# A change to a kernel

A Trainium2 kernel in raw Bass. Each change is traced through the code before it is run; then its result is given, and at the end why.

## The inputs

From the reference program:

~~~python
kernel_name = 'mk_gnn_resnorm_d2_gnn_r32_c5f608'
~~~

The reference program's inputs, by name, type and shape:

~~~text
x: float32 [10000, 512]
src: int32 [5000]
dst: int32 [5000]
edge_attr_512: float32 [5000, 512]
L0_gnn_W: float32 [512, 512]
L0_gnn_b: float32 [512]
L1_gnn_Wq: float32 [512, 512]
L1_gnn_bq: float32 [512]
L1_gnn_Wr: float32 [512, 1536]
L1_gnn_br: float32 [512]
L1_gnn_Wk: float32 [512, 512]
L1_gnn_bk: float32 [512]
L1_gnn_Wv: float32 [512, 512]
L1_gnn_bv: float32 [512]
L1_gnn_Wo: float32 [512, 512]
L1_gnn_bo: float32 [512]
L1_gnn_gamma: float32 [512]
L1_gnn_beta: float32 [512]
~~~

## The kernel

This version passes the check below. Parts that the changes do not touch are left out, as marked.

~~~python
from contextlib import ExitStack
import concourse.bass as bass
from concourse import mybir
F32 = mybir.dt.float32
F32R = mybir.dt.float32r
BF16 = mybir.dt.bfloat16
I32 = mybir.dt.int32
ALU = mybir.AluOpType
ACT = mybir.ActivationFunctionType
AX = mybir.AxisListType
P = 128
N = 10000
E = 5000
D = 512
H = 8
K = D // P
NT = -(-N // P)
NP = NT * P
ET = -(-E // P)
EP = ET * P
BE = 2 * P
NB = EP // BE
# ... lines 23 to 27 left out
WR_EDGE, W0, WR_SRC, WR_DST, WQ, WK, WV, WO = range(8)
# ... lines 29 to 31 left out
HOMES = 12
def wait(eng, sem, count):
    if isinstance(count, int) and count <= 0:
        return
    eng.wait_ge(sem, count)
def wait_alone(eng, sem, count, passed):
    eng.wait_ge(sem, count)
    eng.sem_inc(passed, 1)
def landed(j, s, k, ring):
# ... lines 41 to 47 stand in the diff
    bounds = [head, end] if split is None else [head, split, end]
    for first, last in zip(bounds, bounds[1:]):
# ... lines 50 to 56 stand in the diff
    to = g.x1_homes[i % HOMES][:, 0:n * D].rearrange("p (t d) -> p t d", t=n)
    nc.sync.dma_start(to, g.x1_table[4 * i * P:(4 * i + n) * P, :].rearrange("(t p) d -> p t d", p=P)).then_inc((g.node_in + g.x1_out)[i % HOMES], 16)
class Shared:
    pass
def gnn_kernel(nc, x, dst_in, src_in, eid_in, ea, weights, br, bv, rows, out):
    g = Shared()
    g.x, g.dst_in, g.src_in, g.eid_in, g.ea, g.weights = x, dst_in, src_in, eid_in, ea, weights
    g.br, g.bv, g.rows, g.out = br, bv, rows, out
# ... lines 65 to 71 left out
    g.edge_part = dram("edge_part", [NB, P, K * BE], F32)
    g.sum_table = dram("sum_table", [EP + P, D], F32)
    g.x1_table = dram("x1_table", [NP, D], F32)
    g.coef_table = dram("coef_table", [NB, H, 2 * BE], F32)
    g.msg_table = dram("msg_table", [EP + P, D], F32)
    with ExitStack() as whole:
        def sem(name, ctx=whole):
            return ctx.enter_context(nc.semaphore(name))
# ... lines 80 to 86 left out
        g.node_in = [sem(f"node_rows_in{s}") for s in range(8)]
# ... lines 88 to 90 left out
            g.w_hi = sb(weights_only, "w_hi", [P, NW, K * D], F32R)
            g.w_lo = sb(weights_only, "w_lo", [P, NW, K * D], F32R)
# ... lines 93 to 96 left out
        g.ident = sb(whole, "ident", [P, P])
        g.ones = sb(whole, "ones", [P, P])
# ... lines 99 to 102 left out
        g.edge_idx = sb(whole, "edge_idx", [P, ET, 4], I32)
        g.is_last = sb(whole, "is_last", [P, ET])
        g.br_col = sb(whole, "br_col", [P, K])
        g.bv_col = sb(whole, "bv_col", [P, K])
# ... lines 107 to 111 left out
        def w(half, slot, k, lo=0, n=D):
            return half[:, slot, k * D + lo:k * D + lo + n]
        def product(pe, to, left, right, first, last):
            pe.matmul(to, left[0], right[1], start=first, stop=False)
            pe.matmul(to, left[1], right[0], start=False, stop=False)
            return pe.matmul(to, left[0], right[0], start=False, stop=last)
# ... lines 118 to 124 left out
        g.acc_x = sb(whole, "acc_x", [P, D])
        g.acc_xx = sb(whole, "acc_xx", [P, D])
        g.sum_y = sb(whole, "sum_y", [P, D])
        g.sum_xx = sb(whole, "sum_xx", [P, D])
# ... lines 129 to 132 left out
    sb, sem = g.sb, g.sem
# ... lines 134 to 336 left out
def aggregate_stage(nc, g):
    sb, sem = g.sb, g.sem
    R = 4
    with ExitStack() as ctx:
        ea_rows = sb(ctx, "ea_rows", [P, R, D])
        x_rows = sb(ctx, "x_rows", [P, R, D])
        scaled = sb(ctx, "scaled_rows", [P, 2, D])
        dinv_src = sb(ctx, "dinv_src", [P, R, 1])
# ... lines 345 to 348 left out
        carry = sb(ctx, "count_carry", [ET, 1])
        deg = sb(ctx, "dst_degree", [P, 4, ET])
        ea_hi = sb(ctx, "ea_hi", [P, 2, K, BE], F32R)
        ea_lo = sb(ctx, "ea_lo", [P, 2, K, BE], F32R)
        run = sb(ctx, "run", [P, R, K, P])
        sums = sb(ctx, "sums", [P, 2, D])
        part = sb(ctx, "part", [P, K, BE])
        w_stage = sb(ctx, "w_stage_later", [P, 2, WH])
# ... lines 357 to 363 stand in the diff
        g.row_out = row_out
        r_mm, part_ok, part_out = sem("edge_part_in_psum"), sem("edge_part_ready"), sem("edge_part_out")
        deg_step = sem("dst_degree_step")
        RUNS, ENDS, CARRIED, CARRY_TURNED, COUNTED, TURNED, DEGREES, ROOTS, DINV_DST = 2, 4, 5, 6, 7, 8, 9, 10, 11
        w_in = [sem(f"weights_in{s}") for s in range(2)]
        w_hi_ok, w_lo_ok = sem("later_weights_high"), sem("later_weights_low")
        def by_k(row):
            return row.rearrange("p (k e) -> p k e", k=K)
        with nc.Block() as block:
            @block.gpsimd
            def _(pool):
                def rows_of(table, to, t, i):
                    at = bass.IndirectOffsetOnAxis(ap=g.edge_idx[:, t, i:i + 1], axis=0)
                    return nc.gpsimd.indirect_dma_start(out=to, out_offset=None, in_=table, in_offset=at)
# ... lines 378 to 385 left out
            def _(act):
                act.wait_ge(deg_step, DEGREES)
                nc.scalar.activation(deg[:, 1, :], deg[:, 0, :], ACT.Sqrt).then_inc(deg_step, 1)
                def step(j, s, on):
# ... lines 390 to 520 left out
def node_stage(nc, g):
    sb, sem = g.sb, g.sem
    with ExitStack() as ctx:
        RX = 8
        RS = 4
# ... lines 526 to 542 left out
        ps_t, ps_o = ps[0:2], ps[4:8]
        b_in, b_ok = g.const_in, sem("node_b_ok")
        x_in, rn_in = g.node_in, g.sum_in
        agg_ok = sem("node_agg_ok")
        turned, hi_ok, lo_ok, mm_ok = (sem(n) for n in ("node_turned", "node_high", "node_low", "node_product"))
# ... lines 548 to 554 left out
        with nc.Block() as block:
# ... lines 556 to 652 left out
            def _(pe):
                pe.wait_ge(b_ok, 4)
                def step(j, s, on):
# ... lines 656 to 665 left out
                    if on(3):
# ... lines 667 to 669 left out
                        for k in range(K):
                            tr = pe.transpose(ps_t[h][:, k * P:(k + 1) * P], gr[:, h, k * P:(k + 1) * P], g.ident[:])
                        tr.then_inc(turned, 1)
                sweep(pe, NT, 5, 8, 8, step)
def edge_stage(nc, g):
    sb, sem = g.sb, g.sem
    SN = 4
    with ExitStack() as ctx:
        idx = sb(ctx, "edge_gather_idx", [P, 2, 2], I32)
        idx2 = sb(ctx, "edge_gather_idx2", [P, 2, 1], I32)
        rows = sb(ctx, "edge_rows", [P, 2, 2, D])
        again = sb(ctx, "dst_rows_again", [P, 2, D])
        part = sb(ctx, "part_in", [P, 2, K, BE])
        vt = sb(ctx, "v_turned", [P, 2, K, BE])
        coef = sb(ctx, "coef_all", [P, K, 2, BE])
        carry = sb(ctx, "carry", [P, K])
        q_rows = sb(ctx, "q_rows", [P, 2, D])
        k_rows = sb(ctx, "k_rows", [P, 2, D])
        score = sb(ctx, "score", [P, 2, H])
# ... lines 689 to 692 left out
        expo = sb(ctx, "expo", [H, 2, BE])
        both = sb(ctx, "dst_rows_and_msg", [P, 2, D])
        node = sb(ctx, "node_rows", [P, SN, D])
        bq_row = sb(ctx, "bq_row", [P, D])
        bk_row = sb(ctx, "bk_row", [P, D])
        ps = g.banks(ctx, "pse")
        ps_r, ps_qk, ps_t, ps_o = ps[0:2], ps[2:4], ps[4:6], ps[6:8]
        def scores(b):
            bank = ps_t[1] if isinstance(b, int) and b == NB - 1 else ps_o[1]
            return bank[0:H, 0:BE]
        xt = [h[:, W0, :].rearrange("p (o k e) -> p o k e", o=2, k=K) for h in (g.w_hi, g.w_lo)]
        rt = [h[:, WR_EDGE, 0:K * BE].rearrange("p (k e) -> p k e", k=K) for h in (g.w_hi, g.w_lo)]
        st = [h[:, WR_EDGE, K * BE:].rearrange("p (k e) -> p k e", k=K) for h in (g.w_hi, g.w_lo)]
        def two(banks):
            return [b[:].rearrange("p (m e) -> p m e", m=2) for b in banks]
        const_in, init_ok = g.const_in, sem("edge_init")
        idx_ok, again_idx = sem("edge_idx_ok"), sem("again_idx_ok")
        rows_in = [sem(f"rows_in{s}") for s in range(2)]
        again_in = [sem(f"again_in{s}") for s in range(2)]
        part_in = [sem(f"part_and_starts_in{s}") for s in range(2)]
        turned, x_hi, x_lo = sem("x_turned"), sem("x_high"), sem("x_low")
        r_mm, r_sum, r_hi, r_lo = sem("r_product"), sem("r_summed"), sem("r_high"), sem("r_low")
        q_mm, q_ok, k_mm, k_ok = sem("q_product"), sem("q_rows_ok"), sem("k_product"), sem("k_rows_ok")
        v_mm, v_ok = sem("v_product"), sem("v_ok")
        qk_ok, score_ok, a_t = sem("qk_multiplied"), sem("score_ok"), sem("score_turned")
        gap_ok, exp_ok, cp_ok = sem("gaps_ok"), sem("exp_ok"), sem("coef_ok")
        cp_out, coef_in = sem("coef_stored"), sem("coef_in")
        mul_ok, scan_ok, s_hi, s_lo = sem("v_weighted"), sem("v_summed"), sem("sum_high"), sem("sum_low")
        o_mm, u_ok, m_added, uu_ok, uu_added, xx_ok, xx_added = (sem(n) for n in (
            "o_product", "dst_rows_and_msg_ok", "msg_added", "sums_squared", "sum_squares_added", "dst_rows_squared", "dst_squares_added"))
        u_out = [sem(f"dst_rows_and_msg_out{s}") for s in range(2)]
        g.u_out = u_out
        node_in = sem("node_in")
# ... lines 726 to 731 stand in the diff
            return LAST if isinstance(i, int) and i == NT - 1 else P
        with nc.Block() as block:
            @block.sync
            def _(sp):
                sp.dma_start(bq_row[:], g.rows[1:2, :].to_broadcast([P, D])).then_inc(const_in, 16)
                sp.dma_start(bk_row[:], g.rows[2:3, :].to_broadcast([P, D])).then_inc(const_in, 16)
                def step(j, s, on):
                    if on(4):
                        for q in range(2):
                            sp.wait_ge(u_ok, 2 * (j - 4) + q + 1)
                            sp.dma_start(g.msg_table[bass.ds((j - 4) * BE + q * P, P), :], both[:, q, :]).then_inc(u_out[q], 16)
                    if on(0):
                        if isinstance(j, int) and j == 0:
                            for q in range(2):
                                sp.wait_ge(rows_in[q], 32)
# ... lines 747 to 749 left out
                        sp.dma_start(goes_b[:, s, :], g.goes_row[0:1, bass.ds(j * BE, BE)].to_broadcast([H, BE])).then_inc(part_in[s], 16)
                    if on(2):
                        wait(sp, scan_ok, K * (j - 2))
                        sp.wait_ge(cp_ok, j - 1)
                        c = g.coef_table[bass.ds(j - 2, 1), :, :].rearrange("b h n -> (b h) n")
                        sp.dma_start(c, expo[:].rearrange("h c e -> h (c e)")).then_inc(cp_out, 16)
                        sp.wait_ge(cp_out, 16 * (j - 2) + 16)
                        for half in range(2):
                            of = c.rearrange("(k two) n -> two k n", two=2)[half:half + 1, :, :]
                            sp.dma_start(coef[half * 64:(half + 1) * 64, :, :, :].rearrange("p k c e -> p k (c e)"),
                                         of.to_broadcast([64, K, 2 * BE])).then_inc(coef_in, 16)
                    if on(1):
                        wait(sp, sq_added, SN * (j - 1))
                        for q in range(SN):
                            i = (j - 1) * SN + q
# ... lines 765 to 779 stand in the diff
            @block.gpsimd
            def _(pool):
                nc.gpsimd.memset(carry[:], 0.0).then_inc(init_ok, 1)
                nc.gpsimd.memset(top[:, :, 0:1], 0.0).then_inc(init_ok, 1)
                nc.gpsimd.memset(total[:, :, 0:1], 0.0).then_inc(init_ok, 1)
                def gather(j, q):
                    t = 2 * j + q
                    if not (isinstance(j, int) and j == 0):
                        pool.wait_ge(turned, 4 * (j - 1) + 3 + q)
                    nc.gpsimd.tensor_copy(idx[:, q, 0:1], g.edge_idx[:, bass.ds(t, 1), 1]).then_inc(idx_ok, 1)
                    nc.gpsimd.tensor_copy(idx[:, q, 1:2], g.edge_idx[:, bass.ds(t, 1), 3]).then_inc(idx_ok, 1)
                    wait_alone(pool, idx_ok, 2 * t + 2, g.passed)
# ... lines 792 to 811 stand in the diff
                    if on(4):
                        for q in range(2):
                            t = 2 * (j - 4) + q
                            pool.wait_ge(xx_ok, t + 1)
                            wait(pool, xx_added, t)
                            nc.gpsimd.tensor_tensor(g.sum_xx[:], g.sum_xx[:], again[:, q, :], ALU.add).then_inc(xx_added, 1)
                    if on(3):
                        for q in range(2):
                            t = 2 * (j - 3) + q
                            wait(pool, xx_added, t - 1)
                            nc.gpsimd.tensor_copy(idx2[:, q, :], g.edge_idx[:, bass.ds(t, 1), 3]).then_inc(again_idx, 1)
# ... lines 823 to 829 stand in the diff
                    if not (isinstance(j, int) and j == 0):
                        act.wait_ge(r_mm, j) if o == 0 else act.wait_ge(q_mm, 2 * j)
                    for q in range(2):
                        act.wait_ge(turned, 4 * j + 2 * o + q + 1)
                        nc.scalar.copy(xt[0][:, o, :, q * P:(q + 1) * P], ps_t[q][:].rearrange("p (k e) -> p k e", k=K)).then_inc(x_hi, 1)
                def step(j, s, on):
                    if on(4):
                        for q in range(2):
                            t = 2 * (j - 4) + q
                            act.wait_ge(m_added, t + 1)
                            nc.scalar.activation(ps_o[q][:], both[:, q, :], ACT.Square).then_inc(uu_ok, 1)
                            nc.scalar.activation(again[:, q, :], again[:, q, :], ACT.Square).then_inc(xx_ok, 1)
                    if on(3):
                        act.wait_ge(scan_ok, K * (j - 3) + K)
                        wait(act, o_mm, 2 * (j - 3))
                        nc.scalar.copy(st[0], vt[:, (s - 3) % 2, :, :]).then_inc(s_hi, 1)
                    if on(0):
                        high(j, 0)
                    if on(1):
                        act.wait_ge(r_sum, 2 * j)
                        nc.scalar.copy(rt[0], part[:, (s - 1) % 2, :, :]).then_inc(r_hi, 1)
                    if on(2):
                        act.wait_ge(gap_ok, j - 1)
# ... lines 853 to 860 stand in the diff
                    if on(0):
                        high(j, 1)
                    if on(1):
                        act.wait_ge(v_mm, j)
# ... lines 865 to 871 stand in the diff
                dve.wait_ge(const_in, 80)
                dve.wait_ge(init_ok, 3)
                def low(j, o):
                    for q in range(2):
                        dve.wait_ge(x_hi, 4 * j + 2 * o + q + 1)
                        v.tensor_tensor(xt[1][:, o, :, q * P:(q + 1) * P], ps_t[q][:].rearrange("p (k e) -> p k e", k=K),
                                        xt[0][:, o, :, q * P:(q + 1) * P].bitcast(F32), ALU.subtract).then_inc(x_lo, 1)
                def maxima(b, s):
                    dve.wait_ge(a_t, b + 1)
                    dve.wait_ge(part_in[s], 2 * landed(b, s, 0, 2))
                    m, st0 = top[:, s, :], start_b[:]
                    v.tensor_scalar(st0, goes_b[:, s, :], 1.0, -START, ALU.subtract, ALU.mult).then_inc(mine, 1)
                    dve.wait_ge(mine, MINE * b + 1)
                    v.tensor_tensor_scan(m[:, 1:], st0, scores(b), m[:, 0:1], ALU.add, ALU.max).then_inc(mine, 1)
                    dve.wait_ge(mine, MINE * b + 2)
                    wait(dve, cp_out, 16 * b)
                    v.tensor_copy(top[:, 1 - s, 0:1], m[:, BE:BE + 1])
                    v.tensor_tensor(expo[:, 0, :], m[:, 0:BE], st0, ALU.add).then_inc(mine, 1)
                    dve.wait_ge(mine, MINE * b + 3)
                    v.tensor_tensor(expo[:, 0, :], expo[:, 0, :], m[:, 1:], ALU.subtract)
                    v.tensor_tensor(expo[:, 1, :], scores(b), m[:, 1:], ALU.subtract).then_inc(gap_ok, 1)
                def coefficients(b, s):
                    z = total[:, s, :]
                    dve.wait_ge(exp_ok, b + 1)
                    v.tensor_tensor_scan(z[:, 1:], expo[:, 0, :], expo[:, 1, :], z[:, 0:1], ALU.mult, ALU.add).then_inc(mine, 1)
                    dve.wait_ge(mine, MINE * b + 4)
                    v.tensor_copy(total[:, 1 - s, 0:1], z[:, BE:BE + 1])
                    v.tensor_tensor(expo[:, 0, :], expo[:, 0, :], z[:, 0:BE], ALU.mult)
# ... lines 900 to 930 stand in the diff
                            last = g.is_last[:, bass.ds(t, 1)]
                            dve.wait_ge(o_mm, t + 1)
                            dve.wait_ge(again_in[q], 16 * (j - 4) + 16)
                            wait(dve, u_out[q], 16 * (j - 4))
                            wait(dve, uu_ok, t - 1)
                            v.scalar_tensor_tensor(both[:, q, :], ps_o[q][:], last, again[:, q, :], ALU.mult, ALU.add).then_inc(u_ok, 1)
                            wait(dve, m_added, t)
# ... lines 938 to 947 stand in the diff
                            t = 2 * (j - 4) + q
                            wait(dve, uu_added, t)
                            dve.wait_ge(uu_ok, t + 1)
# ... lines 951 to 991 stand in the diff
                    for q in range(2):
                        i = 4 * j + 2 * o + q
                        pe.wait_ge(rows_in[q], 32 * j + 32)
                        wait(pe, x_lo, i - 1)
                        for k in range(K):
                            tr = pe.transpose(ps_t[q][:, k * P:(k + 1) * P], rows[:, q, o, k * P:(k + 1) * P], g.ident[:])
                        tr.then_inc(turned, 1)
                def by_columns(slots, parts, ms):
                    n = len(slots) * K
                    for m in ms:
                        for i in range(n):
                            slot, k = slots[i // K], i % K
                            mm = g.product(pe, two(ps_r)[m // 2][:, m % 2, :], [g.w(h, slot, k, m * P, P) for h in (g.w_hi, g.w_lo)],
                                           parts(i // K, k), i == 0, i == n - 1)
                    return mm
                def by_rows(to, left, slot):
# ... lines 1008 to 1060 stand in the diff
    RY = 8
    RM = 8
    AHEAD = 6
    PAIR, NORM = 8, 11
    with ExitStack() as ctx:
        more = sb(ctx, "fin_x1_more", [P, HOMES - 8, K * D])
        consts = sb(ctx, "fin_consts", [P, 3, K])
# ... lines 1068 to 1080 left out
        bias = sb(ctx, "fin_bias", [P, RM, 1])
        ps = g.banks(ctx, "psf")
        g.x1_homes = g.x1_homes + [more[:, i, :] for i in range(HOMES - 8)]
        scale = ps[1]
# ... lines 1085 to 1100 left out
        u_ok, sums_ok, tot_ok, var_ok, std_ok, spread_ok, wide_ok, coef_ok = (sem(n) for n in (
            "fin_x_copied", "fin_sums", "fin_totals", "fin_var_ok", "fin_std", "fin_spread_ok", "fin_wide", "fin_coef"))
        u_in = g.sum_in + g.ea_in
        x_in = g.node_in + g.x1_out
# ... lines 1105 to 1165 left out
                def copy(j):
                    i = j // 4
                    act.wait_ge(x_in[i % HOMES], x_before[i % HOMES] + 16 * (i // HOMES + 1))
                    wait(act, sum_ok, j - R + 1)
                    nc.scalar.copy(u(j), x1(j)).then_inc(u_ok, 1)
# ... lines 1171 to 1248 left out
    def padded(rows, n, fill=0):
        to = np.full((n,) + rows.shape[1:], fill, rows.dtype)
# ... lines 1251 to 1272 left out
~~~

## The check

Each version is built for the chip and then run in the instruction-level simulator with its race detector on. The run must end, and the outputs must be finite and agree with the reference within bounds. A version can fail by a data race, a semaphore race, a deadlock, NaN or inf, wrong values, a read of memory that it has not written, or a refusal by the build. The simulator fills memory that was never written with NaN and refuses most reads of bytes that still belong to an earlier tile. The race detector takes semaphore waits and drains, with what follows from them, as order. Queue order serves between TensorE's matmuls and transposes, except in the row-tile case below; on another engine it does not order a compute instruction's write after an earlier compute instruction's read, whatever the distance. It also counts as data races, when nothing orders them, two engines on one PSUM bank and 32-partition quadrant, reads included; two matmuls from different row tiles of one tiling mode into one bank and quadrant; and two Pool instructions in which different Q7 cores both read or both write the same 16 partitions, the cores being counted from each operand's start partition. A wait on an engine's compute instruction covers its earlier compute instructions. Most reads of SBUF or PSUM bytes last written under another tensor's name are refused, padding included.

## Change 1, to the kernel above

~~~diff
--- before.py
+++ after.py
@@ -41,7 +41,7 @@
     if isinstance(j, int):
         return 16 * ((j - k) // ring + 1)
     return (j - s) * (16 // ring) + 16 * ((s - k) // ring + 1)
-def sweep(eng, n, lag, unroll, head, step, split=None):
+def sweep(eng, n, lag, unroll, head, step, split=None, tail=True):
     end = head + (n - head) // unroll * unroll
     for j in range(head):
         step(j, j % unroll, lambda k, of=n, j=j: 0 <= j - k < of)
@@ -50,7 +50,7 @@
         with eng.Fori(0, (last - first) // unroll) as i:
             for s in range(unroll):
                 step(i * unroll + (first + s), s, lambda k, of=n, first=first: first < of)
-    for j in range(end, n + lag):
+    for j in range(end, n + lag) if tail else ():
         step(j, j % unroll, lambda k, of=n, j=j: 0 <= j - k < of)
 def load_x1(nc, g, i):
     n = min(4, NT - 4 * i)
@@ -357,7 +357,7 @@
         ps = g.banks(ctx, "psa")
         ps_ea, ps_x, ps_back, ps_r = ps[0:2], ps[2:4], ps[4:6], ps[6:8]
         ea_in = g.ea_in
-        x_in = [sem(f"x_rows_and_dinv_in{s}") for s in range(R)]
+        x_in = g.x_in = [sem(f"x_rows_and_dinv_in{s}") for s in range(R)]
         scaled_ok, ea_t, x_t = sem("rows_scaled"), sem("ea_transposed"), sem("x_transposed")
         ea_hi_ok, ea_lo_ok, scan_ok, back_ok = (sem(n) for n in ("ea_high", "ea_low", "rows_summed", "sums_turned"))
         row_ok, row_out = sem("sum_rows_ready"), [sem(f"sum_rows_out{s}") for s in range(2)]
@@ -726,6 +726,14 @@
         sq_ok, sq_added, x_added = sem("square_ok"), sem("square_added"), sem("node_added")
         mine = sem("edge_vector_step")
         MINE = 5
+        coef_wide = sem("coef_wide")
+        Z = NB - 1
+        pick = part[0:H, 0, 0:2, :].rearrange("h k (two p) -> h (k two) p", two=2)
+        wide = ps_t + ps_r
+        late = [again, rows[:, :, 0, :], rows[:, :, 1, :]]
+        late_in = [(again_in, 16 * NB - 32), (rows_in, 32 * NB + 16), (g.x_in, 32 * ET // 4 + 16)]
+        late_u = [both, both, k_rows]
+        late_o = [ps_o, ps_qk, ps_o]
         def nodes_up_to(b):
             return min(SN * (b + 1), NT) if isinstance(b, int) else SN * (b + 1)
         def n_nodes(i):
@@ -765,15 +773,31 @@
                             if isinstance(i, int) and i >= NT:
                                 continue
                             sp.dma_start(node[:, q, :], g.x1_table[bass.ds(i * P, P), :]).then_inc(node_in, 16)
-                    if isinstance(j, int) and j == NB:
-                        sp.wait_ge(r_mm, NB)
-                        for i in range(4):
-                            load_x1(nc, g, i)
-                    if isinstance(j, int) and j == NB + 1:
-                        sp.wait_ge(q_mm, 2 * NB)
-                        for i in range(4, 6):
-                            load_x1(nc, g, i)
-                sweep(sp, NB, 4, 2, 6, step)
+                sweep(sp, NB, 4, 2, 6, step, tail=False)
+                def store_u(b):
+                    for q in range(2):
+                        sp.wait_ge(u_ok, 2 * b + q + 1)
+                        sp.dma_start(g.msg_table[b * BE + q * P:b * BE + (q + 1) * P, :], late_u[max(b - Z + 2, 0)][:, q, :]).then_inc(u_out[q], 16)
+                store_u(Z - 3)
+                sp.wait_ge(r_mm, NB)
+                for i in range(4):
+                    load_x1(nc, g, i)
+                sp.wait_ge(scan_ok, K * (Z - 1))
+                sp.wait_ge(cp_ok, Z)
+                c = g.coef_table[Z - 1, :, :]
+                sp.dma_start(c, expo[:].rearrange("h c e -> h (c e)")).then_inc(cp_out, 16)
+                sp.wait_ge(cp_out, 16 * Z)
+                for half in range(2):
+                    of = c.rearrange("(k two) n -> two k n", two=2)[half:half + 1, :, :]
+                    sp.dma_start(coef[half * 64:(half + 1) * 64, :, :, :].rearrange("p k c e -> p k (c e)"), of.to_broadcast([64, K, 2 * BE])).then_inc(coef_in, 16)
+                sp.wait_ge(q_mm, 2 * NB)
+                for i in range(4, 6):
+                    load_x1(nc, g, i)
+                sp.wait_ge(sq_added, SN * Z)
+                for q in range(NT - SN * Z):
+                    sp.dma_start(node[:, q, :], g.x1_table[(SN * Z + q) * P:(SN * Z + q + 1) * P, :]).then_inc(node_in, 16)
+                for b in range(Z - 2, NB):
+                    store_u(b)
                 sp.wait_ge(const_in, 80)
                 for q in range(2):
                     sp.wait_ge(u_out[q], 16 * NB)
@@ -792,20 +816,19 @@
                     for o in range(2):
                         nc.gpsimd.indirect_dma_start(out=rows[:, q, o, :], out_offset=None, in_=g.x1_table,
                                                      in_offset=bass.IndirectOffsetOnAxis(ap=idx[:, q, o:o + 1], axis=0)).then_inc(rows_in[q], 16)
+                def weigh(b):
+                    for q in range(2):
+                        pool.wait_ge(k_ok, 2 * b + q + 1)
+                        nc.gpsimd.tensor_tensor(k_rows[:, q, :], k_rows[:, q, :], q_rows[:, q, :], ALU.mult).then_inc(qk_ok, 1)
                 def step(j, s, on):
                     if on(0):
                         gather(j, 0)
                         gather(j, 1)
                     if on(2):
-                        if not (isinstance(j, int) and j == NB + 1):
-                            for q in range(2):
-                                pool.wait_ge(k_ok, 2 * (j - 2) + q + 1)
-                                nc.gpsimd.tensor_tensor(k_rows[:, q, :], k_rows[:, q, :], q_rows[:, q, :], ALU.mult).then_inc(qk_ok, 1)
+                        weigh(j - 2)
                         pool.wait_ge(node_in, 16 * nodes_up_to(j - 2))
                         for q in range(SN):
                             i = (j - 2) * SN + q
-                            if isinstance(i, int) and i >= NT:
-                                continue
                             wait(pool, x_added, i)
                             r = slice(0, n_nodes(i))
                             nc.gpsimd.tensor_tensor(g.acc_x[r, :], g.acc_x[r, :], node[r, q, :], ALU.add).then_inc(x_added, 1)
@@ -823,7 +846,51 @@
                             wait_alone(pool, again_idx, t + 1, g.passed)
                             nc.gpsimd.indirect_dma_start(out=again[:, q, :], out_offset=None, in_=g.x1_table,
                                                          in_offset=bass.IndirectOffsetOnAxis(ap=idx2[:, q, :], axis=0)).then_inc(again_in[q], 16)
-                sweep(pool, NB, 4, 2, 6, step)
+                sweep(pool, NB, 4, 2, 6, step, tail=False)
+                def add_nodes(b):
+                    pool.wait_ge(node_in, 16 * nodes_up_to(b))
+                    for i in range(SN * b, nodes_up_to(b)):
+                        pool.wait_ge(x_added, i)
+                        n = slice(0, n_nodes(i))
+                        nc.gpsimd.tensor_tensor(g.acc_x[n, :], g.acc_x[n, :], node[n, i - SN * b, :], ALU.add).then_inc(x_added, 1)
+                def take_node_squares(b, dst_squares):
+                    for i in range(SN * b, nodes_up_to(b)):
+                        pool.wait_ge(sq_ok, i + 1)
+                        pool.wait_ge(sq_added, i)
+                        pool.wait_ge(xx_added, dst_squares)
+                        n = slice(0, n_nodes(i))
+                        nc.gpsimd.tensor_tensor(g.sum_xx[n, :], g.sum_xx[n, :], node[n, i - SN * b, :], ALU.subtract).then_inc(sq_added, 1)
+                def add_dst_squares(b, rows_of, nodes):
+                    for q in range(2):
+                        t = 2 * b + q
+                        pool.wait_ge(xx_ok, t + 1)
+                        pool.wait_ge(xx_added, t)
+                        pool.wait_ge(sq_added, nodes)
+                        nc.gpsimd.tensor_tensor(g.sum_xx[:], g.sum_xx[:], rows_of[:, q, :], ALU.add).then_inc(xx_added, 1)
+                weigh(Z - 1)
+                add_nodes(Z - 1)
+                add_dst_squares(Z - 3, again, SN * (Z - 1))
+                for i in range(3):
+                    for q in range(2):
+                        t = 2 * (Z - 2 + i) + q
+                        if i == 0:
+                            pool.wait_ge(xx_added, t - 1)
+                        elif i == 1:
+                            pool.wait_ge(turned, 4 * NB)
+                        nc.gpsimd.indirect_dma_start(out=late[i][:, q, :], out_offset=None, in_=g.x1_table,
+                                                     in_offset=bass.IndirectOffsetOnAxis(ap=g.edge_idx[:, t, 3:4], axis=0)).then_inc(late_in[i][0][q], 16)
+                pool.wait_ge(r_lo, NB - 1)
+                nc.gpsimd.affine_select(out=pick, in_=g.ones[0:H, :].unsqueeze(1).to_broadcast([H, K, P]), compare_op=ALU.is_ge, fill=0.0, base=0,
+                                        pattern=[[P, K], [1, P]], channel_multiplier=-(D // H)).then_inc(init_ok, 1)
+                pool.wait_ge(init_ok, 4)
+                nc.gpsimd.affine_select(out=pick, in_=pick, compare_op=ALU.is_ge, fill=0.0, base=D // H - 1,
+                                        pattern=[[-P, K], [-1, P]], channel_multiplier=D // H).then_inc(init_ok, 1)
+                weigh(Z)
+                take_node_squares(Z - 1, 2 * (Z - 2))
+                add_nodes(Z)
+                take_node_squares(Z, 2 * (Z - 2))
+                for i in range(3):
+                    add_dst_squares(Z - 2 + i, late[i], NT)
             @block.scalar
             def _(act):
                 def high(j, o):
@@ -853,8 +920,6 @@
                         nc.scalar.activation(expo[:], expo[:], ACT.Exp, scale=float(D // H) ** -0.5).then_inc(exp_ok, 1)
                         for q in range(SN):
                             i = (j - 2) * SN + q
-                            if isinstance(i, int) and i >= NT:
-                                continue
                             act.wait_ge(x_added, i + 1)
                             r = slice(0, n_nodes(i))
                             nc.scalar.activation(node[r, q, :], node[r, q, :], ACT.Square).then_inc(sq_ok, 1)
@@ -865,7 +930,43 @@
                         wait(act, s_lo, j - 2)
                         for m in range(K):
                             nc.scalar.activation(vt[:, (s - 1) % 2, m, :], two(ps_r)[m // 2][:, m % 2, :], ACT.Identity, bias=g.bv_col[:, m:m + 1]).then_inc(v_ok, 1)
-                sweep(act, NB, 4, 2, 6, step)
+                sweep(act, NB, 4, 2, 6, step, tail=False)
+                def squares(b, u, rows_of, to):
+                    for q in range(2):
+                        act.wait_ge(m_added, 2 * b + q + 1)
+                        nc.scalar.activation(to[q][:], u[:, q, :], ACT.Square).then_inc(uu_ok, 1)
+                        nc.scalar.activation(rows_of[:, q, :], rows_of[:, q, :], ACT.Square).then_inc(xx_ok, 1)
+                def exponents(b):
+                    act.wait_ge(gap_ok, b + 1)
+                    nc.scalar.activation(expo[:], expo[:], ACT.Exp, scale=float(D // H) ** -0.5).then_inc(exp_ok, 1)
+                def node_squares(b):
+                    for i in range(SN * b, nodes_up_to(b)):
+                        act.wait_ge(x_added, i + 1)
+                        n = slice(0, n_nodes(i))
+                        nc.scalar.activation(node[n, i - SN * b, :], node[n, i - SN * b, :], ACT.Square).then_inc(sq_ok, 1)
+                def sum_high(b):
+                    act.wait_ge(scan_ok, K * b + K)
+                    act.wait_ge(o_mm, 2 * b)
+                    nc.scalar.copy(st[0], vt[:, b % 2, :, :]).then_inc(s_hi, 1)
+                squares(Z - 3, both, again, ps_o)
+                exponents(Z - 1)
+                node_squares(Z - 1)
+                act.wait_ge(r_sum, 2 * NB)
+                nc.scalar.copy(rt[0], part[:, Z % 2, :, :]).then_inc(r_hi, 1)
+                sum_high(Z - 2)
+                exponents(Z)
+                act.wait_ge(v_mm, NB)
+                act.wait_ge(s_lo, Z - 1)
+                for m in range(K):
+                    nc.scalar.activation(vt[:, Z % 2, m, :], two(ps_r)[m // 2][:, m % 2, :], ACT.Identity, bias=g.bv_col[:, m:m + 1]).then_inc(v_ok, 1)
+                sum_high(Z - 1)
+                squares(Z - 2, late_u[0], late[0], late_o[0])
+                node_squares(Z)
+                for m in range(K):
+                    act.wait_ge(scan_ok, K * Z + m + 1)
+                    nc.scalar.copy(rt[0][:, m, :], vt[:, Z % 2, m, :]).then_inc(s_hi, 1)
+                squares(Z - 1, late_u[1], late[1], late_o[1])
+                squares(Z, late_u[2], late[2], late_o[2])
             @block.vector
             def _(dve):
                 v = nc.vector
@@ -900,31 +1001,48 @@
                     v.reciprocal(start_b[:], z[:, 1:]).then_inc(mine, 1)
                     dve.wait_ge(mine, MINE * b + 5)
                     v.tensor_tensor(expo[:], expo[:], start_b[:].unsqueeze(1).to_broadcast([H, 2, BE]), ALU.mult).then_inc(cp_ok, 1)
-                def sums_of_v(b, s):
+                def weigh_v(b, s):
                     dve.wait_ge(coef_in, 32 * b + 32)
                     dve.wait_ge(v_ok, K * b + K)
                     v.tensor_tensor(vt[:, s, :, :], vt[:, s, :, :], coef[:, :, 1, :], ALU.mult).then_inc(mul_ok, 1)
                     dve.wait_ge(mul_ok, 2 * b + 1)
-                    for m in range(K):
-                        v.tensor_tensor_scan(vt[:, s, m, :], coef[:, m, 0, :], vt[:, s, m, :], carry[:, m:m + 1], ALU.mult, ALU.add).then_inc(scan_ok, 1)
+                def scan_v(s, m):
+                    v.tensor_tensor_scan(vt[:, s, m, :], coef[:, m, 0, :], vt[:, s, m, :], carry[:, m:m + 1], ALU.mult, ALU.add).then_inc(scan_ok, 1)
+                def keep_carry(b, s):
                     dve.wait_ge(scan_ok, K * b + K)
                     v.tensor_copy(carry[:], vt[:, s, :, BE - 1]).then_inc(mul_ok, 1)
-                def add_q(b):
-                    for q in range(2):
-                        dve.wait_ge(q_mm, 2 * b + q + 1)
-                        wait(dve, qk_ok, 2 * (b - 1) + q + 1)
-                        v.tensor_tensor(q_rows[:, q, :], ps_qk[q][:], bq_row[:], ALU.add).then_inc(q_ok, 1)
+                def sums_of_v(b, s):
+                    weigh_v(b, s)
+                    for m in range(K):
+                        scan_v(s, m)
+                    keep_carry(b, s)
+                def sum_low(b, s):
+                    dve.wait_ge(s_hi, b + 1)
+                    v.tensor_tensor(st[1], vt[:, s, :, :], st[0].bitcast(F32), ALU.subtract).then_inc(s_lo, 1)
+                def add_q(b, q):
+                    dve.wait_ge(q_mm, 2 * b + q + 1)
+                    wait(dve, qk_ok, 2 * (b - 1) + q + 1)
+                    v.tensor_tensor(q_rows[:, q, :], ps_qk[q][:], bq_row[:], ALU.add).then_inc(q_ok, 1)
+                def add_k(b, q):
+                    dve.wait_ge(k_mm, 2 * b + q + 1)
+                    v.tensor_tensor(k_rows[:, q, :], ps_qk[q][:], bk_row[:], ALU.add).then_inc(k_ok, 1)
+                def sum_scores(b, q):
+                    dve.wait_ge(qk_ok, 2 * b + q + 1)
+                    wait(dve, a_t, b)
+                    v.tensor_reduce(score[:, q, :], k_rows[:, q, :].rearrange("p (h d) -> p h d", h=H), AX.X, ALU.add).then_inc(score_ok, 1)
+                def add_part(b, s):
+                    r = part[:, s, :, :]
+                    dve.wait_ge(r_mm, b + 1)
+                    dve.wait_ge(part_in[s], 2 * landed(b, s, 0, 2))
+                    for h in range(2):
+                        v.tensor_tensor(r[:, 2 * h:2 * h + 2, :], two(ps_r)[h], r[:, 2 * h:2 * h + 2, :], ALU.add).then_inc(r_sum, 1)
+                def r_low(b, s):
+                    dve.wait_ge(r_hi, b + 1)
+                    v.tensor_tensor(rt[1], part[:, s, :, :], rt[0].bitcast(F32), ALU.subtract).then_inc(r_lo, 1)
                 def step(j, s, on):
-                    final = isinstance(j, int) and j == NB
                     if on(2):
                         for q in range(2):
-                            t = 2 * (j - 2) + q
-                            dve.wait_ge(k_mm, t + 1)
-                            v.tensor_tensor(k_rows[:, q, :], ps_qk[q][:], bk_row[:], ALU.add).then_inc(k_ok, 1)
-                        if isinstance(j, int) and j == NB + 1:
-                            for q in range(2):
-                                dve.wait_ge(k_ok, 2 * (j - 2) + q + 1)
-                                v.tensor_tensor(k_rows[:, q, :], k_rows[:, q, :], q_rows[:, q, :], ALU.mult).then_inc(qk_ok, 1)
+                            add_k(j - 2, q)
                     if on(4):
                         for q in range(2):
                             t = 2 * (j - 4) + q
@@ -938,10 +1056,7 @@
                             v.scalar_tensor_tensor(g.sum_y[:], ps_o[q][:], last, g.sum_y[:], ALU.mult, ALU.add).then_inc(m_added, 1)
                     if on(2):
                         for q in range(2):
-                            t = 2 * (j - 2) + q
-                            dve.wait_ge(qk_ok, t + 1)
-                            wait(dve, a_t, j - 2)
-                            v.tensor_reduce(score[:, q, :], k_rows[:, q, :].rearrange("p (h d) -> p h d", h=H), AX.X, ALU.add).then_inc(score_ok, 1)
+                            sum_scores(j - 2, q)
                     if on(4):
                         dve.wait_ge(sq_added, nodes_up_to(j - 3))
                         for q in range(2):
@@ -951,41 +1066,112 @@
                             v.tensor_tensor(g.acc_xx[:], g.acc_xx[:], ps_o[q][:], ALU.add).then_inc(uu_added, 1)
                     if on(3):
                         sums_of_v(j - 3, (s - 3) % 2)
-                        dve.wait_ge(s_hi, j - 2)
-                        v.tensor_tensor(st[1], vt[:, (s - 3) % 2, :, :], st[0].bitcast(F32), ALU.subtract).then_inc(s_lo, 1)
-                    r = part[:, (s - 1) % 2, :, :]
+                        sum_low(j - 3, (s - 3) % 2)
                     if on(1):
-                        dve.wait_ge(r_mm, j)
-                        dve.wait_ge(part_in[(s - 1) % 2], 2 * landed(j, s, 1, 2))
-                        for h in range(2):
-                            v.tensor_tensor(r[:, 2 * h:2 * h + 2, :], two(ps_r)[h], r[:, 2 * h:2 * h + 2, :], ALU.add).then_inc(r_sum, 1)
+                        add_part(j - 1, (s - 1) % 2)
                     if on(2):
                         maxima(j - 2, s)
                     if on(0):
                         low(j, 0)
                     if on(1):
-                        dve.wait_ge(r_hi, j)
-                        v.tensor_tensor(rt[1], r, rt[0].bitcast(F32), ALU.subtract).then_inc(r_lo, 1)
-                    if final:
-                        add_q(j - 1)
+                        r_low(j - 1, (s - 1) % 2)
                     if on(2):
                         coefficients(j - 2, s)
-                    if on(1) and not final:
-                        add_q(j - 1)
+                    if on(1):
+                        for q in range(2):
+                            add_q(j - 1, q)
                     if on(0):
                         low(j, 1)
                     if on(2):
                         for q in range(SN):
                             i = (j - 2) * SN + q
-                            if isinstance(i, int) and i >= NT:
-                                continue
                             dve.wait_ge(sq_ok, i + 1)
                             wait(dve, sq_added, i)
                             if q == 0:
                                 wait(dve, uu_added, 2 * (j - 4) + 2)
                             rows_of = slice(0, n_nodes(i))
                             v.tensor_tensor(g.acc_xx[rows_of, :], g.acc_xx[rows_of, :], node[rows_of, q, :], ALU.add).then_inc(sq_added, 1)
-                sweep(dve, NB, 4, 2, 6, step)
+                sweep(dve, NB, 4, 2, 6, step, tail=False)
+                def add_rows(b, q, o, rows_of, rows_sem, rows_count, to):
+                    t = 2 * b + q
+                    dve.wait_ge(o_mm, t + 1)
+                    dve.wait_ge(rows_sem[q], rows_count)
+                    if to is k_rows:
+                        dve.wait_ge(score_ok, 2 * NB)
+                    else:
+                        dve.wait_ge(u_out[q], 16 * b)
+                        dve.wait_ge(uu_ok, t - 1)
+                    v.scalar_tensor_tensor(to[:, q, :], o[q][:], g.is_last[:, t:t + 1], rows_of[:, q, :], ALU.mult, ALU.add).then_inc(u_ok, 1)
+                def add_messages(b, q, o):
+                    t = 2 * b + q
+                    dve.wait_ge(m_added, t)
+                    v.scalar_tensor_tensor(g.sum_y[:], o[q][:], g.is_last[:, t:t + 1], g.sum_y[:], ALU.mult, ALU.add).then_inc(m_added, 1)
+                def add_sum_squares(b, q, o):
+                    t = 2 * b + q
+                    dve.wait_ge(uu_added, t)
+                    dve.wait_ge(uu_ok, t + 1)
+                    v.tensor_tensor(g.acc_xx[:], g.acc_xx[:], o[q][:], ALU.add).then_inc(uu_added, 1)
+                def late_rows(i, q):
+                    add_rows(Z - 2 + i, q, late_o[i], late[i], late_in[i][0], late_in[i][1], late_u[i])
+                    add_messages(Z - 2 + i, q, late_o[i])
+                for q in range(2):
+                    add_k(Z - 1, q)
+                for q in range(2):
+                    add_rows(Z - 3, q, ps_o, again, again_in, 16 * (Z - 2), both)
+                    add_messages(Z - 3, q, ps_o)
+                for q in range(2):
+                    sum_scores(Z - 1, q)
+                dve.wait_ge(sq_added, SN * (Z - 1))
+                for q in range(2):
+                    add_sum_squares(Z - 3, q, ps_o)
+                maxima(Z - 1, (Z - 1) % 2)
+                weigh_v(Z - 2, Z % 2)
+                scan_v(Z % 2, 0)
+                add_part(Z, Z % 2)
+                scan_v(Z % 2, 1)
+                r_low(Z, Z % 2)
+                add_q(Z, 0)
+                scan_v(Z % 2, 2)
+                add_q(Z, 1)
+                scan_v(Z % 2, 3)
+                keep_carry(Z - 2, Z % 2)
+                coefficients(Z - 1, (Z - 1) % 2)
+                for q in range(2):
+                    add_k(Z, q)
+                sum_low(Z - 2, Z % 2)
+                for q in range(2):
+                    sum_scores(Z, q)
+                maxima(Z, Z % 2)
+                weigh_v(Z - 1, (Z - 1) % 2)
+                coefficients(Z, Z % 2)
+                for m in range(K):
+                    scan_v((Z - 1) % 2, m)
+                keep_carry(Z - 1, (Z - 1) % 2)
+                late_rows(0, 0)
+                sum_low(Z - 1, (Z - 1) % 2)
+                late_rows(0, 1)
+                for q in range(2):
+                    add_sum_squares(Z - 2, q, late_o[0])
+                def last_low(m):
+                    dve.wait_ge(s_hi, Z + m + 1)
+                    v.tensor_tensor(rt[1][:, m, :], vt[:, Z % 2, m, :], rt[0][:, m, :].bitcast(F32), ALU.subtract).then_inc(s_lo, 1)
+                dve.wait_ge(v_ok, K * NB)
+                dve.wait_ge(mul_ok, 2 * Z)
+                for m in range(K):
+                    to = vt[:, Z % 2, m, :]
+                    dve.wait_ge(coef_wide, m + 1)
+                    v.tensor_tensor(to, to, wide[m][:, BE:], ALU.mult).then_inc(mul_ok, 1)
+                    dve.wait_ge(mul_ok, 2 * Z + m + 1)
+                    v.tensor_tensor_scan(to, wide[m][:, 0:BE], to, carry[:, m:m + 1], ALU.mult, ALU.add).then_inc(scan_ok, 1)
+                    if m >= 1:
+                        last_low(m - 1)
+                last_low(K - 1)
+                for i in (1, 2):
+                    for q in range(2):
+                        late_rows(i, q)
+                for i in (1, 2):
+                    for q in range(2):
+                        add_sum_squares(Z - 2 + i, q, late_o[i])
             @block.tensor
             def _(pe):
                 def turn(j, o):
@@ -1008,53 +1194,85 @@
                     for k in range(K):
                         mm = g.product(pe, to, left(k), [g.w(h, slot, k) for h in (g.w_hi, g.w_lo)], k == 0, k == K - 1)
                     return mm
-                def turn_scores(j):
-                    pe.wait_ge(score_ok, 2 * (j - 2) + 2)
-                    wait(pe, uu_added, 2 * j - 6)
-                    for q in range(2):
-                        tr = pe.transpose(scores(j - 2)[:, q * P:(q + 1) * P], score[:, q, :], g.ident[:])
+                def turn_scores(b):
+                    pe.wait_ge(score_ok, 2 * b + 2)
+                    if not (isinstance(b, int) and b == Z):
+                        wait(pe, uu_added, 2 * b - 2)
+                    for q in range(2):
+                        tr = pe.transpose(scores(b)[:, q * P:(q + 1) * P], score[:, q, :], g.ident[:])
                     tr.then_inc(a_t, 1)
-                def messages(j, q):
-                    wait(pe, uu_added, 2 * (j - 4) + q + 1)
+                def messages(b, q):
+                    wait(pe, uu_added, 2 * (b - 1) + q + 1)
                     if q == 0:
-                        pe.wait_ge(s_lo, j - 2)
-                    elif isinstance(j, int) and j > NB:
-                        pe.wait_ge(gap_ok, NB - 1)
+                        pe.wait_ge(s_lo, b + 1)
                     else:
-                        pe.wait_ge(gap_ok, j - 1)
+                        pe.wait_ge(gap_ok, b + 2)
                     by_rows(ps_o[q][:], lambda k: [h[:, k, q * P:(q + 1) * P] for h in st], WO).then_inc(o_mm, 1)
-                def keys(j):
-                    for q in range(2):
-                        pe.wait_ge(q_ok, 2 * (j - 1) + q + 1)
-                        by_rows(ps_qk[q][:], lambda k: [h[:, k, q * P:(q + 1) * P] for h in rt], WK).then_inc(k_mm, 1)
+                def keys(b, q):
+                    pe.wait_ge(q_ok, 2 * b + q + 1)
+                    by_rows(ps_qk[q][:], lambda k: [h[:, k, q * P:(q + 1) * P] for h in rt], WK).then_inc(k_mm, 1)
+                def queries(b, q):
+                    wait(pe, k_ok, 2 * (b - 1) + q + 1)
+                    by_rows(ps_qk[q][:], lambda k: [h[:, 1, k, q * P:(q + 1) * P] for h in xt], WQ).then_inc(q_mm, 1)
+                def left_x(o, k):
+                    return [h[:, o, k, :] for h in xt]
+                def left_r(o, k):
+                    return [h[:, k, :] for h in rt]
                 def step(j, s, on):
-                    final = isinstance(j, int) and j == NB
                     if on(1):
                         pe.wait_ge(x_lo, 4 * j)
                         wait(pe, v_ok, K * (j - 1))
-                        by_columns([WR_SRC, WR_DST], lambda o, k: [h[:, o, k, :] for h in xt], range(K)).then_inc(r_mm, 1)
+                        by_columns([WR_SRC, WR_DST], left_x, range(K)).then_inc(r_mm, 1)
                     if on(2):
-                        turn_scores(j)
+                        turn_scores(j - 2)
                     if on(0):
                         turn(j, 0)
                     if on(1):
                         for q in range(2):
-                            wait(pe, k_ok, 2 * (j - 2) + q + 1)
-                            by_rows(ps_qk[q][:], lambda k: [h[:, 1, k, q * P:(q + 1) * P] for h in xt], WQ).then_inc(q_mm, 1)
-                    if final:
-                        pe.wait_ge(r_lo, j)
-                        keys(j)
+                            queries(j - 1, q)
                     if on(3):
-                        messages(j, 0)
-                        messages(j, 1)
+                        messages(j - 3, 0)
+                        messages(j - 3, 1)
                     if on(0):
                         turn(j, 1)
                     if on(1):
                         pe.wait_ge(r_lo, j)
-                        by_columns([WV], lambda o, k: [h[:, k, :] for h in rt], range(K)).then_inc(v_mm, 1)
-                        if not final:
-                            keys(j)
-                sweep(pe, NB, 3, 2, 6, step)
+                        by_columns([WV], left_r, range(K)).then_inc(v_mm, 1)
+                        for q in range(2):
+                            keys(j - 1, q)
+                sweep(pe, NB, 3, 2, 6, step, tail=False)
+                pe.wait_ge(x_lo, 4 * NB)
+                pe.wait_ge(v_ok, K * Z)
+                by_columns([WR_SRC, WR_DST], left_x, range(0, 2))
+                turn_scores(Z - 1)
+                by_columns([WR_SRC, WR_DST], left_x, range(2, K)).then_inc(r_mm, 1)
+                for q in range(2):
+                    queries(Z, q)
+                pe.wait_ge(r_lo, NB)
+                for q in range(2):
+                    keys(Z, q)
+                by_columns([WV], left_r, range(0, 2))
+                turn_scores(Z)
+                by_columns([WV], left_r, range(2, K)).then_inc(v_mm, 1)
+                for q in range(2):
+                    messages(Z - 2, q)
+                pe.wait_ge(init_ok, 5)
+                pe.wait_ge(cp_ok, NB)
+                for m in range(K):
+                    if m == 2:
+                        pe.wait_ge(v_ok, K * NB)
+                    pe.matmul(wide[m][:], pick[:, m, :], expo[:].rearrange("h c e -> h (c e)"), start=True, stop=True).then_inc(coef_wide, 1)
+                pe.wait_ge(s_lo, Z)
+                pe.wait_ge(k_ok, 2 * NB)
+                for q in range(2):
+                    by_rows(late_o[1][q][:], lambda k: [h[:, k, q * P:(q + 1) * P] for h in st], WO).then_inc(o_mm, 1)
+                pe.wait_ge(uu_added, 2 * (Z - 1))
+                for k in range(K):
+                    pe.wait_ge(s_lo, Z + k + 1)
+                    for q in range(2):
+                        mm = g.product(pe, late_o[2][q][:], [h[:, k, q * P:(q + 1) * P] for h in rt], [g.w(h, WO, k) for h in (g.w_hi, g.w_lo)], k == 0, k == K - 1)
+                        if k == K - 1:
+                            mm.then_inc(o_mm, 1)
 def finish_stage(nc, g):
     sb, sem = g.sb, g.sem
     R = 8
~~~

### Trace

1. Hunks, in order.
- `sweep` gains `tail`; `tail=False` drops steps 20..23 (20..22 on PE).
- `x_in` is also published as `g.x_in`.
- Edge stage: semaphore `coef_wide`; `Z`=19; `pick` in part slot 0; `wide` = banks 4,5,0,1; tables `late`, `late_in`, `late_u`, `late_o`.
- SP: hand-written tail (stores, x1 loads, coefficients of 18, nodes).
- Pool: `weigh`, node sums, node squares subtracted from `sum_xx`, late gathers, two selects.
- ACT: squares, exponents, `sum_high`, last-block copies into `rt[0]`.
- DVE: helpers split out, tail interleaved, last block weighted from PSUM.
- PE: split products, `pick` matmuls, final messages from `rt`.

2. Constants: NT=79, ET=40, NB=20, K=4, H=8. `end`=6+14=20, so the loops run j=0..19. Left over are on(1) b=19, on(2) b=18,19, on(3) b=17..19 and on(4) b=16..19. SP stores 16, then 17..19; the other tails cover the same sets. The skipped `i >= NT` guards mattered only for i=79, which now falls in the tail: `range(SN*b, nodes_up_to(b))` stops at 79, and SP loads 79-76=3.

3. `landed(b, s, 0, 2)` in `add_part` replaces `landed(j, s, 1, 2)`. For symbolic j and s=0 the old value was 8j; the new one is 8(j-2)+16=8j. For s=1 both are 8(j-1)+16. For b=19 it is 160, doubled to 320. Equal.

4. Gather counts. `again_in` 288 = 16·17+16. `rows_in` 640+16=656. `x_in`: two DMAs per row tile, ten tiles per slot, 320+16=336; the aggregate loop is left out, but the semaphore name and the count formula agree. `sem` defaults to `whole`, so the semaphore outlives its stage. Are the targets free? `again`: t=34 waits `xx_added` 33, the Pool read of (16,0); t=35 waits 34. `rows`: `turned` 80 covers every transpose. The index comes from `g.edge_idx[:, t, 3:4]`, the same column as `idx2`.

5. `pick` sits in `part[0:H, 0, 0:2, :]`. Slot 0 last served b=18. `pool.wait_ge(r_lo, NB - 1)` means `r_low(18)` is done, and that waited for `r_hi` 19. Block 19 uses slot 1. Values: 0 <= 128k+p-64h <= 63, so h=2k+p//64, which is the mapping of the old half-by-half broadcast. The in-place second select waits `init_ok` 4; PE waits 5. DVE's wait for 3 is past, since `r_lo` 19 comes from DVE after it.

6. `wide` matmuls: fp32 [8,128] by [8,512] into one full bank. The Trainium skill on PSUM allows 512 fp32 per bank. Banks 4,5: the x reads ended at `x_lo` 80, and `scores(19)` in bank 5 is read by `maxima(19)`, before `cp_ok` 20. Banks 0,1 are guarded by `v_ok` 80. `expo` is final at `cp_ok` 20. DVE reads a bank only after `coef_wide` m+1 while PE writes a different one. Each DVE op has one PSUM input. `[:, BE:]` holds the weights and `[:, 0:BE]` the decays, as in `coef[..., 1, :]` and `coef[..., 0, :]`.

7. DVE tail against its partners. `add_k(18)` needs the keys of PE step 19. `add_rows(16)` needs `o_mm` 33 and `again_in` 272. `sum_scores(18)` needs `weigh(18)`, first in Pool's tail. `add_sum_squares(16)` brings `uu_added` to 34, which `turn_scores(18)` needs (2·18-2). That yields `a_t` 19 and `maxima(18)`. `weigh_v(17)` needs `coef_in` 576, from SP step 19. `add_part(19)` needs `r_mm` 20, which PE gives after `turn_scores(18)`. No circle.

8. `r_low(19)` needs `r_hi` 20 from ACT, behind `node_squares(18)`, which needs only Pool's `add_nodes(18)`. Overwriting `rt`: `r_sum` 40 follows `r_mm` 20, which follows the b=18 keys and v product. `coefficients(18)` waits `exp_ok` 19. `add_k(19)` waits keys(19), behind `r_lo` 20. `sum_low(17)` waits `s_hi` 18, whose copy waits `o_mm` 34.

9. Block 19 scores: Pool reaches `weigh(19)` after `add_dst_squares(16)`, the gathers and the selects, none needing a later DVE step. `maxima(19)` waits `cp_out` 304; SP issues that store after `scan_ok` 72 and `cp_ok` 19, both earlier in DVE. Overwriting `start_b` after a DVE read is ordered through `a_t` 20, whose transposes wait `score_ok` 40. `mine` runs 95+1 to 95+5.

10. `coef` for b=18 is overwritten after `scan_ok` 72, so b=17's reads have ended. `weigh_v(18)` waits 608. `vt` slot 1 is refilled by ACT behind `s_lo` 18, which is `sum_low(17)`. The last block waits `mul_ok` 38, so `carry` from `keep_carry(18)` is settled, then 39+m before each scan.

11. `rt` as the last left operand: ACT copies at `scan_ok` 77+m. Those scans follow `coef_wide`, which PE issues after the last v product and keys, so the old `rt` is dead. `s_hi` 20+m and `s_lo` 20+m match `last_low` and `pe.wait_ge(s_lo, Z + k + 1)`. The two groups interleaved over k are in banks 6 and 7, so `first_mm` in one cannot clear the other.

12. `ps_qk` for b=18: `k_ok` 40 covers its last reader. `ps_o` for b=19: `uu_added` 36 is `add_sum_squares(17)`. Before block 17, messages wait 33/34 and `gap_ok` 19, which frees the b=18 scores.

13. `both` for b=18 needs `u_out` 288, store 17. SP places that after `sq_added` 76. Does this close a circle? Pool's `take_node_squares(18, 34)` needs `sq_ok` 76 from ACT, already passed, and comes after `weigh(19)`, which DVE served earlier. No. `k_rows` for b=19: `score_ok` 40 orders it after the last reduction. The stores end at `u_out` 320, awaited by SP.

14. `sum_xx` has node squares subtracted while `acc_xx` skips them. `sum_xx` held only squares of dst rows, the part removed from the total; the finishing lines are left out, but the original split (node and u squares in one, dst squares in the other) makes the difference unchanged. The updates chain: 34 in `xx_added`, then `sq_added` 72..79, then the waits for NT. DVE's 72nd increment is awaited by Pool, so the change of incrementer is ordered.

15. Node slots: SP overwrites after `sq_added` 76; `node_in` reaches 1264. `load_x1` keeps its old conditions `r_mm` 20 and `q_mm` 40; `rt` and `st` were still live at those points before, so those homes do not cover WR_EDGE.

16. Weighing: every traced count closes and no cycle appears. The riskiest new access is PE writing `wide[1]` and `wide[2]` over scores and v products, closed by `cp_ok` NB and `v_ok` K*NB; next is the reuse of `rt`, closed through `scan_ok` and `coef_wide`. Residual risk lies in the one extra semaphore and the hidden finishing lines. The forecast is a pass.

Verdict before the run: it passes the check (chance of passing: 88 in 100).

### Result

The version passed the check. It also gave the right result on a Trainium2 chip.

## Why change 1 passed

A near version deadlocked:

~~~text
DeadlockException: Deadlock detected!
simulate(): machine quiescent with 41 timeline(s) still parked — deadlock:
  core 0 I-4995: parked on SemWait { wait: SyncWait { sync_type: semaphore, id: 222, ant_name: Some("dst_rows_and_msg_ok"), wait_mode: sem_ge_imm, wait_value: Some(35), wait_reg: None }, receive_overhead_ns: 0 }
  core 0 I-5621: parked on SemWait { wait: SyncWait { sync_type: semaphore, id: 231, ant_name: Some("square_ok"), wait_mode: sem_ge_imm, wait_value: Some(77), wait_reg: None }, receive_overhead_ns: 8 }
[cut]
~~~

From that version to this one:

~~~diff
--- before.py
+++ after.py
@@ -1197,5 +1197,6 @@
                 def turn_scores(b):
                     pe.wait_ge(score_ok, 2 * b + 2)
-                    wait(pe, uu_added, 2 * b - 2)
+                    if not (isinstance(b, int) and b == Z):
+                        wait(pe, uu_added, 2 * b - 2)
                     for q in range(2):
                         tr = pe.transpose(scores(b)[:, q * P:(q + 1) * P], score[:, q, :], g.ident[:])
~~~

The easiest place to break is the last score transpose. With `Z` = 19, an unconditional `wait(pe, uu_added, 2 * b - 2)` asks for 36. On Vector, 36 comes from `add_sum_squares(Z - 2, q, late_o[0])`, issued after `maxima(Z, Z % 2)`. That call waits for `a_t` 20, which only this transpose gives: a circle.

The near version's message fits. SP is parked at `dst_rows_and_msg_ok` 35, the first wait of `store_u` for b = 17; `late_rows(0, 0)` behind `maxima(Z, Z % 2)` would give it. The wait for `square_ok` 77 is likely Pool's `take_node_squares(Z, 2 * (Z - 2))`, since ACT reaches `node_squares(Z)` only after `exponents(Z)` and `squares(Z - 2, ...)`. The cut message does not print the PE and Vector waits.

The line that differs, `if not (isinstance(b, int) and b == Z)`, drops the wait. That is safe because `scores` puts block 19 in `ps_t[1]`, not `ps_o[1]`, whose readers the wait protected. The earlier readers of `ps_t[1]` are covered by `pe.wait_ge(x_lo, 4 * NB)`, 80. The rule comes from the code: an engine cannot wait for an increment that its own later work must release.

The trace in hindsight. The forecast was right. Steps 7 and 9 decided it, but neither took up the place that broke nearby. Step 7 recounts `turn_scores(18)` at `uu_added` 34, and step 9 follows block 19 without naming the exemption or the 36 it avoids. Step 6 does place the block 19 scores in bank 5 with `x_lo` 80, half of the reason. Steps 4, 14 and 15 rest on left-out lines: the aggregate loop, the finishing arithmetic of `sum_xx`, and the homes that `load_x1` fills. The pass settles those doubts for the simulator's check, and the reported right result on the chip agrees.

To carry over. When a loop's tail is unrolled by hand and the Vector work is reordered, recount each TensorE wait against the new Vector order, and check that a wait guarding one PSUM bank still applies where the last block uses another bank.
